# Moving the per-quad score, adjacency and feature loads from the GpSimd DMA queue to the SP queue, with a later schedule for the attention steps

A Trainium2 kernel in raw Bass, reviewed for correctness before it was run.

## The reference

~~~python
import numpy as np
import jax
import jax.numpy as jnp
def _softmax(x, axis=-1):
    return jax.nn.softmax(x, axis=axis)
def _gelu(x):
    return jax.nn.gelu(x, approximate=True)
def _silu(x):
    return jax.nn.silu(x)
def _sigmoid(x):
    return jax.nn.sigmoid(x)
def _layernorm(x, axis=-1, eps=1e-05):
    m = jnp.mean(x, axis=axis, keepdims=True)
    v = jnp.var(x, axis=axis, keepdims=True)
    return (x - m) / jnp.sqrt(v + eps)
def _scatter_add(tgt, idx, src, axis=0):
    return tgt.at[idx].add(src)
def _segment_sum(src, seg, n):
    return jax.ops.segment_sum(src, seg, n)
kernel_name = 'mk_adj_preln_d2_adj_r2_15b897'
def setup_inputs(seed: int=0):
    np.random.seed(seed)
    _w = jnp.asarray
    def _rec_inputs():
        import jax
        import jax.numpy as jnp
        _gk = jax.random.key(seed)
        x = -0.001547 + 1.001 * jax.random.normal(jax.random.fold_in(_gk, 1), (64, 128, 128), jnp.float32)
        _a = jax.random.bernoulli(jax.random.fold_in(_gk, 2), 0.125, (64, 128, 128))
        _a = jnp.logical_or(_a, jnp.swapaxes(_a, -1, -2))
        _a = jnp.logical_or(_a, jnp.eye(128, dtype=bool))
        adj = _a.astype(jnp.int32)
        return (x, adj)
    x, adj = _rec_inputs()
    def _L0_gnn_setup():
        import jax, jax.numpy as jnp
        import numpy as np
        EPS = 1e-05
        NEG = jnp.float32(-9000000000000000.0)
        def _leaky(z):
            return jnp.where(z >= 0, z, 0.01 * z)
        key = jax.random.key(seed)
        ks = jax.random.split(key, 12)
        B, N, d_in, d_hid, d_out = (4, 256, 128, 128, 128)
        d_mid = d_in // 2
        s = lambda fan: 1.0 / np.sqrt(fan)
        inp = {'x': jax.random.normal(ks[0], (B, N, d_in), dtype=jnp.float32), 'A_init': jax.random.randint(ks[1], (B, N, N), 0, 2, dtype=jnp.int32), 'W1': jax.random.normal(ks[2], (d_mid, d_in), dtype=jnp.float32) * s(d_in), 'b1': jnp.zeros((d_mid,), dtype=jnp.float32), 'g1': jnp.ones((d_mid,), dtype=jnp.float32), 'be1': jnp.zeros((d_mid,), dtype=jnp.float32), 'W2': jax.random.normal(ks[3], (1, d_mid), dtype=jnp.float32) * s(d_mid), 'b2': jnp.zeros((1,), dtype=jnp.float32), 'Wg': jax.random.normal(ks[4], (d_hid, d_in), dtype=jnp.float32) * s(d_in), 'bg': jnp.zeros((d_hid,), dtype=jnp.float32), 'gg': jnp.ones((d_hid,), dtype=jnp.float32), 'beg': jnp.zeros((d_hid,), dtype=jnp.float32), 'Wt': jax.random.normal(ks[5], (d_out, d_in + d_hid), dtype=jnp.float32) * s(d_in + d_hid), 'bt': jnp.zeros((d_out,), dtype=jnp.float32)}
        return inp
    _L0_gnn_all = _L0_gnn_setup()
    _L0_gnn_in = {k: v for k, v in _L0_gnn_all.items() if k in ('W1', 'b1', 'g1', 'be1', 'W2', 'b2', 'Wg', 'bg', 'gg', 'beg', 'Wt', 'bt')}
    del _L0_gnn_all
    def _L1_gnn_setup():
        import jax, jax.numpy as jnp
        import numpy as np
        B, N, F_IN, F_OUT = (8, 1024, 128, 128)
        ALPHA = 0.2
        NEG_INF = -9000000000000000.0
        key = jax.random.key(seed)
        k1, k2, k3, k4 = jax.random.split(key, 4)
        mag = 0.1
        inputs = jax.random.normal(k1, (B, N, F_IN), dtype=jnp.float32)
        adj = jax.random.randint(k2, (B, N, N), 0, 2, dtype=jnp.int32)
        W = jax.random.uniform(k3, (F_IN, F_OUT), dtype=jnp.float32, minval=-mag, maxval=mag)
        a = jax.random.uniform(k4, (2 * F_OUT, 1), dtype=jnp.float32, minval=-mag, maxval=mag)
        return {'inputs': inputs, 'adj': adj, 'W': W, 'a': a}
    _L1_gnn_all = _L1_gnn_setup()
    _L1_gnn_in = {k: v for k, v in _L1_gnn_all.items() if k in ('W', 'a')}
    del _L1_gnn_all
    return {'x': x, 'adj': adj, 'L0_gnn_W1': _L0_gnn_in['W1'], 'L0_gnn_b1': _L0_gnn_in['b1'], 'L0_gnn_g1': _L0_gnn_in['g1'], 'L0_gnn_be1': _L0_gnn_in['be1'], 'L0_gnn_W2': _L0_gnn_in['W2'], 'L0_gnn_b2': _L0_gnn_in['b2'], 'L0_gnn_Wg': _L0_gnn_in['Wg'], 'L0_gnn_bg': _L0_gnn_in['bg'], 'L0_gnn_gg': _L0_gnn_in['gg'], 'L0_gnn_beg': _L0_gnn_in['beg'], 'L0_gnn_Wt': _L0_gnn_in['Wt'], 'L0_gnn_bt': _L0_gnn_in['bt'], 'L1_gnn_W': _L1_gnn_in['W'], 'L1_gnn_a': _L1_gnn_in['a']}
def reference(x, adj, L0_gnn_W1, L0_gnn_b1, L0_gnn_g1, L0_gnn_be1, L0_gnn_W2, L0_gnn_b2, L0_gnn_Wg, L0_gnn_bg, L0_gnn_gg, L0_gnn_beg, L0_gnn_Wt, L0_gnn_bt, L1_gnn_W, L1_gnn_a):
    import jax
    import jax.numpy as jnp
    def _L0_gnn_ref(x, A_init, W1, b1, g1, be1, W2, b2, Wg, bg, gg, beg, Wt, bt):
        import jax, jax.numpy as jnp
        import numpy as np
        EPS = 1e-05
        NEG = jnp.float32(-9000000000000000.0)
        def _leaky(z):
            return jnp.where(z >= 0, z, 0.01 * z)
        D = jnp.abs(x[:, :, None, :] - x[:, None, :, :])
        h = jnp.einsum('bijc,oc->bijo', D, W1) + b1
        m = jnp.mean(h, axis=(0, 1, 2))
        v = jnp.mean((h - m) ** 2, axis=(0, 1, 2))
        h = (h - m) / jnp.sqrt(v + EPS) * g1 + be1
        h = _leaky(h)
        s = jnp.einsum('bijo,uo->biju', h, W2)[..., 0] + b2[0]
        s = jnp.where(A_init > 0, s, NEG)
        A = jax.nn.softmax(s, axis=-1)
        y = jnp.einsum('bij,bjc->bic', A, x)
        y = y @ Wg.T + bg
        mg = jnp.mean(y, axis=(0, 1))
        vg = jnp.mean((y - mg) ** 2, axis=(0, 1))
        y = (y - mg) / jnp.sqrt(vg + EPS) * gg + beg
        y = _leaky(y)
        out = jnp.concatenate([x, y], axis=2) @ Wt.T + bt
        return out
    def _L1_gnn_ref(inputs, adj, W, a):
        import jax, jax.numpy as jnp
        import numpy as np
        B, N, F_IN, F_OUT = (8, 1024, 128, 128)
        ALPHA = 0.2
        NEG_INF = -9000000000000000.0
        h = jnp.einsum('bnf,fo->bno', inputs, W)
        attn_self = h @ a[:F_OUT]
        attn_neigh = h @ a[F_OUT:]
        dense = attn_self + jnp.swapaxes(attn_neigh, 1, 2)
        dense = jnp.where(dense >= 0, dense, ALPHA * dense)
        attention = jnp.where(adj > 0, dense, NEG_INF)
        attention = jax.nn.softmax(attention, axis=1)
        h_prime = jnp.einsum('bnm,bmo->bno', attention, h)
        return jax.nn.elu(h_prime)
    h = jnp.maximum(_layernorm(x, axis=-1), 0.0)
    x = x + _L0_gnn_ref(h, adj, L0_gnn_W1, L0_gnn_b1, L0_gnn_g1, L0_gnn_be1, L0_gnn_W2, L0_gnn_b2, L0_gnn_Wg, L0_gnn_bg, L0_gnn_gg, L0_gnn_beg, L0_gnn_Wt, L0_gnn_bt)
    h = jnp.maximum(_layernorm(x, axis=-1), 0.0)
    x = x + _L1_gnn_ref(h, adj, L1_gnn_W, L1_gnn_a)
    return x
_drawn_inputs = setup_inputs
def setup_inputs(seed=0):
    import zlib
    import numpy as np
    out = dict(_drawn_inputs(seed))
    spreads = {'L0_gnn_b1': (0.0, 0.8),
     'L0_gnn_g1': (1.0, 0.2),
     'L0_gnn_be1': (0.0, 0.405),
     'L0_gnn_bg': (0.0, 0.8),
     'L0_gnn_gg': (1.0, 0.2),
     'L0_gnn_beg': (0.0, 0.1),
     'L0_gnn_bt': (0.0, 0.1)}
    factors = {}
    for name, (base, spread) in spreads.items():
        noise = np.random.default_rng([zlib.crc32(name.encode()), seed]).standard_normal(out[name].shape)
        drawn = base * np.exp(spread * noise) if base else spread * noise
        out[name] = jnp.asarray(drawn.astype(out[name].dtype))
    for name, factor in factors.items():
        out[name] = (out[name] * factor).astype(out[name].dtype)
    return out
~~~

## The kernel before

This version passed the check below.

Parts that the change does not touch are left out, as marked.

~~~python
from contextlib import ExitStack
import numpy as np
import concourse.bass as bass
from concourse import mybir
F32 = mybir.dt.float32
I32 = mybir.dt.int32
ALU = mybir.AluOpType
ACT = mybir.ActivationFunctionType
AX = mybir.AxisListType
B, N, C = 64, 128, 128
MID = 64
EPS = 1e-5
NEG = -9e15
SLOPE0, SLOPE1 = 0.01, 0.2
QUAD = 4
NQ = B // QUAD
PAIRS = float(B * N * N)
BLK = 8
NBLK = N // BLK
WIDE = 1024
BANK = 512
DIAG = 5
LAST = 8
CHUNKS = [[k, NBLK - 2 - k] for k in range(7)] + [[7]]
CHUNKS.insert(DIAG, None)
NCH = len(CHUNKS)
TILES = [2] * LAST + [1]
FLAT = sum(TILES) * BANK
PER = 2 * NCH
ROUNDS = 5
ROUND_END = [1, 3, 5, 7, 8]
SLOTS = 6
RECT = 2
LAG1 = 1
LAG = 3
KEEP = (0, 1, 3, 4, 6, 7)
KEPT = [k for k in range(PER) if k % NCH in KEEP]
PLAIN = [k for k in range(PER) if k % NCH not in KEEP]
NK, NP = len(KEPT), len(PLAIN)
PLAIN_SLOTS = NP // 2
ZRING = 4
LRING = 6
NR = 2 * ROUNDS
ROUND_ENDS = [e + NCH * c for c in range(2) for e in ROUND_END]
def strip(block):
    return BLK * (block + 1), N - BLK * (block + 1)
def two_layers(nc, x, adj, adj_t, w1, w1_tt, wg_t, wt1_t, wt2_t, l1_w, l1_wt, cols, bt_rows,
               ident_in, fold_in, half_in, out):
    flat = nc.dram_tensor("score_rows", [B, FLAT], F32, kind="Internal").ap()
    kept_dram = nc.dram_tensor("kept_products", [NQ, NK, 128, 2 * BANK], F32, kind="Internal").ap()
# ... lines 51 to 54 left out
    with ExitStack() as ctx:
        def sb(name, shape, dt=F32):
            return ctx.enter_context(nc.sbuf_tensor(name, shape, dt))
        def sem(name):
            return ctx.enter_context(nc.semaphore(name))
# ... lines 60 to 106 left out
        psum = ctx.enter_context(nc.psum_tensor("psum", [128, 8, BANK], F32))
# ... lines 108 to 144 left out
        row_ready = sem("row_ready")
        rows_stored = [sem("rows_stored0"), sem("rows_stored1")]
        s_up_clear = sem("s_up_clear")
        s_in = sem("s_in")
        adj_in = sem("adj_in")
        hq_in = sem("hq_in")
        diag_set = sem("diag_set")
        s_half_ready = sem("s_half_ready")
        mask_ready = sem("mask_ready")
        s_sum = sem("s_sum")
        s_masked = sem("s_masked")
# ... lines 156 to 160 left out
        prob_tr_ready = sem("prob_tr_ready")
        mixed = sem("mixed")
        mix_ready = sem("mix_ready")
        y_mm = sem("y_mm")
# ... lines 165 to 183 left out
        def group(g):
            return h_nat[:, 16 * g:16 * g + 16, :]
        def sq_tile(g):
            return diff[g][:, :, :].rearrange("p a (b c) -> p (a b) c", c=C)
# ... lines 188 to 196 left out
        def rounds_before(i, k):
            back = 0
            if k < 0:
                k += PER
                back = 1
            return (i - back) * NR + next(n for n, e in enumerate(ROUND_ENDS) if k <= e) + 1
        def ended(i, k, lag, depth):
            m = k - lag
            if m >= 0:
                return [(i, ROUND_ENDS.index(m))] if m in ROUND_ENDS else []
            return [(i - 1, ROUND_ENDS.index(m + PER))] if depth > 0 and m + PER in ROUND_ENDS else []
        def att_steps(table, i, k, depth):
            found = []
            if k in table and depth > 0:
                found.append((table[k], i - 1))
            if k + PER in table and depth > 1:
                found.append((table[k + PER], i - 2))
            return found
        def att_rest(table):
            return [(table[p], NQ - 2) for p in sorted(table) if p >= PER] + [(table[p], NQ - 1) for p in sorted(table)]
        @block.sync
        def _(sp):
            for g in range(4):
                sp.dma_start(h_nat[:, 16 * g:16 * g + 16, :], x_n[:, 16 * g:16 * g + 16, :]).then_inc(x_in[g], 16)
            def store_rows(i, c):
                sp.wait_ge(row_ready, (i * 2 + c + 1) * ROUNDS)
                dst = flat[bass.ds(i * QUAD + 2 * c, 2), :]
                for q in range(4):
                    sp.dma_start(dst[:, 0:16 * BANK].rearrange("b (r q x) -> b r q x", q=4, x=BANK)[:, :, q, :],
                                 s_row[c][32 * q:32 * q + 2, 0:4, :]).then_inc(rows_stored[c], 16)
                sp.dma_start(dst[:, 16 * BANK:FLAT], s_row[c][0:2, 4, :]).then_inc(rows_stored[c], 16)
            def store_kept(i):
                for n in range(NK):
                    sp.wait_ge(prod_free, chunk_at(i, KEPT[n]) + 1)
                    sp.dma_start(kept_dram[bass.ds(i, 1), n, :, :].rearrange("a p x -> p (a x)"),
                                 kept[n % ZRING][:, :]).then_inc(kept_stored[n % ZRING], 16)
            store_kept(0)
            with sp.Fori(1, NQ) as i:
                store_kept(i)
            for z in range(ZRING):
                sp.wait_ge(kept_stored[z], NQ * NK // ZRING * 16)
            sp.wait_ge(kept_counted, NQ * NK)
            sp.wait_ge(prod_ready[0], NQ * PER)
            def load_kept(i, n, depth):
                if depth > 0 or n >= LRING:
                    back, m = (0, n - LRING) if n >= LRING else (1, n - LRING + NK)
                    sp.wait_ge(round_done, rounds_before(i - back, KEPT[m]))
                sp.dma_start(loaded[n % LRING][:, :],
                             kept_dram[bass.ds(i, 1), n, :, :].rearrange("a p x -> p (a x)"))\
                  .then_inc(kept_in[n % LRING], 16)
            def graphs(i, depth):
                for n in range(NK):
                    if n == 2 and depth > 0:
                        store_rows(i - 1, 0)
                    if n == 8 and depth > 0:
                        store_rows(i - 1, 1)
                    load_kept(i, n, depth)
            graphs(0, 0)
            graphs(1, 1)
            with sp.Fori(2, NQ) as i:
                graphs(i, 2)
            store_rows(NQ - 1, 0)
            store_rows(NQ - 1, 1)
            final["sync"](sp, x_n, out_n, adj_tn, h_nat, h_tr, y_ready)
        @block.gpsimd
        def _(pool):
            nc.gpsimd.memset(minus_half[:, :], -0.5)
            nc.gpsimd.memset(ones[:, :], 1.0)
            nc.gpsimd.memset(w2_rows[:, :], 0.0)
            nc.gpsimd.memset(keep_rows[:, :], 0.0)
            nc.gpsimd.memset(lin_rows[:, :, :], 0.0).then_inc(consts_set, 1)
            nc.gpsimd.memset(s_up[:, :, :], 0.0).then_inc(s_up_clear, 1)
            pool.wait_ge(consts_set, 1)
            for g in range(4):
                pool.wait_ge(var_ready, g + 1)
                nc.gpsimd.tensor_tensor(ln_rstd(g), ln_var(g), minus_half[:, 0:16], ALU.pow).then_inc(rstd_ready, 1)
            pool.wait_ge(stat_var, 1)
            nc.gpsimd.tensor_tensor(sc(11), sc(10), minus_half[:, 0:1], ALU.pow).then_inc(stat_rstd, 1)
            def load_scores(i, first):
                for c in range(2):
                    pool.wait_ge(rows_stored[c], (i + 1) * 5 * 16)
                if not first:
                    pool.wait_ge(s_half_ready, i)
                else:
                    pool.wait_ge(s_up_clear, 1)
                src = flat[bass.ds(i * QUAD, QUAD), :]
                for k, blocks in enumerate(CHUNKS):
                    at = k * WIDE
                    if blocks is None:
                        pool.dma_start(s_dg[:, :, :], src[:, at:at + WIDE].rearrange("b (p j) -> p b j", j=BLK))\
                          .then_inc(s_in, 16)
                        continue
                    for blk in blocks:
                        j0, n = strip(blk)
                        pool.dma_start(s_up[BLK * blk:BLK * blk + BLK, :, j0:N],
                                     src[:, at:at + BLK * n].rearrange("b (p j) -> p b j", j=n))\
                          .then_inc(s_in, 16)
                        at += BLK * n
            def load_graphs(i, first):
                if not first:
                    pool.wait_ge(mask_ready, i)
                    pool.wait_ge(mixed, i)
                pool.dma_start(adj_sb[:, :, :], adj_n[:, bass.ds(i * QUAD, QUAD), :]).then_inc(adj_in, 16)
                pool.dma_start(h_q[:, :, :], h_nat[:, bass.ds(i * QUAD, QUAD), :]).then_inc(hq_in, 16)
            def assemble(i):
                pool.wait_ge(s_in, (i + 1) * 16 * 16)
                if not isinstance(i, int) or i > 0:
                    pool.wait_ge(s_sum, i)
                nc.gpsimd.tensor_tensor(s_all[:, :, :].rearrange("p b (k j) -> p b k j", j=BLK),
                                        s_dg[:, :, :].unsqueeze(2).broadcast_to([N, QUAD, NBLK, BLK]),
                                        half[:, :, :].unsqueeze(1).broadcast_to([N, QUAD, NBLK, BLK]),
                                        ALU.mult).then_inc(diag_set, 1)
                pool.wait_ge(adj_in, (i + 1) * 16)
                if not isinstance(i, int) or i > 0:
                    pool.wait_ge(s_masked, i)
                pool.wait_ge(diag_set, i + 1)
                nc.gpsimd.tensor_tensor(s_all[:, :, :], s_all[:, :, :], s_up[:, :, :], ALU.add)\
                  .then_inc(s_half_ready, 1)
                nc.gpsimd.tensor_scalar(mneg[:, :, :], adj_sb[:, :, :], 0.0, NEG, ALU.is_le, ALU.mult)\
                  .then_inc(mask_ready, 1)
            pool.wait_ge(weights_in, 16 * 12)
            load_graphs(0, True)
            load_scores(0, True)
            assemble(0)
            with pool.Fori(1, NQ) as i:
                load_graphs(i, False)
                load_scores(i, False)
                assemble(i)
            pool.wait_ge(bn2_var, 1)
            nc.gpsimd.tensor_tensor(bag[:, 3:4], bag[:, 2:3], minus_half[:, 0:1], ALU.pow).then_inc(bn2_rstd, 1)
            final["gpsimd"](pool, bt_sb, minus_half)
        @block.scalar
        def _(act):
            for t, src in ((w1_sb, w1), (w1tt_sb, w1_tt), (wg_sb, wg_t), (wt1_sb, wt1_t), (wt2_sb, wt2_t),
                           (l1w_sb, l1_w), (l1wt_sb, l1_wt), (col, cols), (bt_sb, bt_rows),
                           (ident, ident_in), (fold, fold_in)):
                act.dma_start(t[:, :], src).then_inc(weights_in, 16)
            act.dma_start(half[:, :, :], half_in).then_inc(weights_in, 16)
            for g in range(4):
                act.wait_ge(centred, g + 1)
                nc.scalar.activation(sq_tile(g), group(g), ACT.Square).then_inc(squared, 1)
                if g > 0:
                    act.wait_ge(turned, g)
                    nc.scalar.copy(h_tr[:, 16 * g - 16:16 * g, :], tr_tile(g - 1)).then_inc(h_tr_ready, 1)
            act.wait_ge(turned, 4)
            nc.scalar.copy(h_tr[:, 48:64, :], tr_tile(3)).then_inc(h_tr_ready, 1)
            def absolute(phase, i, k):
                n = WIDE if k % NCH != LAST else BANK
                at, slot = diff_place(phase, i, k)
                act.wait_ge(diff_ready[phase], at + 1)
                tile = diff[slot][:, :, 0:n]
                acc = sum_d[:, bass.ds(i * NP + PLAIN.index(k), 1)] if phase == 0 and k in PLAIN else None
                nc.scalar.activation(tile, tile, ACT.Abs, accum_out=acc).then_inc(abs_ready[phase], 1)
            def take(i, k, depth):
                t = TILES[k % NCH]
                act.wait_ge(prod_ready[0], chunk_at(i, k) + 1)
                tile = prod[k % 3][:, 0:t, :]
                if k in PLAIN:
                    nc.scalar.activation(tile, tile, ACT.Square, bias=sc(0),
                                         accum_out=sum_q[:, bass.ds(i * NP + PLAIN.index(k), 1)]).then_inc(prod_free, 1)
                    return
                n = KEPT.index(k)
# ... lines 359 to 362 left out
            def pass1_body(i, first):
                for k in range(PER):
                    absolute(0, i, k)
                    if k > 0:
                        if first and k - 1 == PLAIN[0]:
                            act.wait_ge(shift_ready, 1)
                        take(i, k - 1, 0 if first else 1)
                    elif not first:
                        take(i - 1, PER - 1, 1)
            pass1_body(0, True)
            with act.Fori(1, NQ) as i:
                pass1_body(i, False)
            take(NQ - 1, PER - 1, 1)
            def rectify(i, k, depth):
                t = TILES[k % NCH]
                if depth > 0 or k >= SLOTS:
                    act.wait_ge(round_done, rounds_before(i, k - SLOTS))
                if k in PLAIN:
                    p = PLAIN.index(k)
                    act.wait_ge(prod_ready[1], i * NP + p + 1)
                    src = prod[p % 2][:, 0:t, :].rearrange("p a b -> p (a b)")
                else:
                    n = KEPT.index(k)
                    act.wait_ge(kept_in[n % LRING], (i * (NK // LRING) + n // LRING + 1) * 16)
                    src = loaded[n % LRING][:, :]
                nc.scalar.activation(relu[k % SLOTS][:, 0:t * BANK], src, ACT.Relu, bias=sc(14), scale=sc(12))\
                  .then_inc(relu_ready, 1)
            def exps(i):
                act.wait_ge(s_shifted, i + 1)
                nc.scalar.activation(prob[:, :, :], s_all2[:, :, :], ACT.Exp).then_inc(exp_done, 1)
            def pass2_body(i, depth):
                for k in range(PER):
                    if k in PLAIN:
                        absolute(1, i, k)
                    if k >= RECT:
                        rectify(i, k - RECT, depth)
                    elif depth > 0:
                        rectify(i - 1, k - RECT + PER, depth - 1)
                    for step, j in att_steps({16: exps}, i, k, depth):
                        step(j)
            act.wait_ge(pass2_ready, 1)
            pass2_body(0, 0)
            pass2_body(1, 1)
            with act.Fori(2, NQ) as i:
                pass2_body(i, 2)
            for k in range(PER - RECT, PER):
                rectify(NQ - 1, k, 2)
            exps(NQ - 1)
            act.wait_ge(bn2_ready, 1)
            final["scalar"](act, bag, h_nat, h_tr)
        @block.tensor
        def _(pe):
            pe.wait_ge(weights_in, 16 * 12)
            nc.tensor.matmul(psum[:, 0, 0:1], l1wt_sb[:, :], A1, start=True, stop=True)
            nc.tensor.matmul(psum[:, 0, 1:2], l1wt_sb[:, :], A2, start=True, stop=True).then_inc(wa_mm, 1)
            pe.wait_ge(wa_ready, 1)
            for g in range(4):
                pe.wait_ge(h_ready, g + 1)
                if g >= 2:
                    pe.wait_ge(h_tr_ready, g - 1)
                for b in range(16):
                    last = nc.tensor.transpose(tr_tile(g)[:, b // 4, 128 * (b % 4):128 * (b % 4) + 128],
                                               h_nat[:, 16 * g + b, :], ident[:, :])
                last.then_inc(turned, 1)
            pe.wait_ge(h_tr_ready, 4)
            def products(phase, i, k):
                at, slot = diff_place(phase, i, k)
                n = k % 3 if phase == 0 else PLAIN.index(k) % 2
                pe.wait_ge(abs_ready[phase], at + 1)
                for t in range(TILES[k % NCH]):
                    for g in range(2):
                        last = nc.tensor.matmul(prod[n][MID * g:MID * g + MID, t, :], w1tt_sb[:, 0:MID],
                                                diff[slot][:, g, t * BANK:t * BANK + BANK],
                                                start=True, stop=True)
                last.then_inc(prod_ready[phase], 1)
            def pass1_body(i, first):
                for k in range(PER):
                    if not (first and k < 3):
                        pe.wait_ge(prod_free, chunk_at(i, k) - 2)
                    products(0, i, k)
                    if first and k == PLAIN[0]:
                        nc.tensor.matmul(score[0][:, 0:1], w1tt_sb[:, :], sum_d[:, 0:1],
                                         start=True, stop=True).then_inc(shift_mm, 1)
            pass1_body(0, True)
            with pe.Fori(1, NQ) as i:
                pass1_body(i, False)
            pe.wait_ge(stat_sums, 1)
            nc.tensor.matmul(score[0][:, 1:2], w1tt_sb[:, :], sc(3), start=True, stop=False)
            nc.tensor.matmul(score[0][:, 1:2], fold[:, :], sc(22), start=False, stop=True)
            nc.tensor.matmul(score[0][:, 2:3], fold[:, :], sc(6), start=True, stop=True).then_inc(stat_mm, 1)
            pe.wait_ge(stat_lin, 1)
            nc.tensor.matmul(score[0][:, 3:4], w1_sb[:, :], st[0:MID, 16:17], start=True, stop=True)
            nc.tensor.matmul(score[0][:, 4:5], ones[:, :], st[0:MID, 17:18], start=True, stop=True).then_inc(stat_lin_mm, 1)
            pe.wait_ge(pass2_ready, 1)
            def parts(done):
                c, r = divmod(done, ROUNDS)
                return [(q, c * NCH + (4 * r + q) // 2, q % 2) for q in range(4 if r < ROUNDS - 1 else 1)]
            def slopes(i, done, depth):
                if depth > 0 or done >= 2:
# ... lines 462 to 464 left out
                for g in range(2):
                    for q, k, t in tiles:
                        if k in PLAIN:
                            slot = diff_place(1, 0, k)[1]
                            last = nc.tensor.matmul(bank[32 * q:32 * q + 32, :], lin_rows[:, g, :],
                                                    diff[slot][:, g, t * BANK:t * BANK + BANK],
                                                    start=(g == 0), stop=False)
                        elif g == 0:
                            n = KEPT.index(k)
                            if t == 0:
                                pe.wait_ge(kept_in[n % LRING], (i * (NK // LRING) + n // LRING + 1) * 16)
                            last = nc.tensor.matmul(bank[32 * q:32 * q + 32, :], keep_rows[:, :],
                                                    loaded[n % LRING][:, t * BANK:t * BANK + BANK],
                                                    start=True, stop=False)
                last.then_inc(lin_done, 1)
            def scores(i, done):
                pe.wait_ge(relu_ready, chunk_at(i, ROUND_ENDS[done]) + 1)
                for q, k, t in parts(done):
                    last = nc.tensor.matmul(score[done % 2][32 * q:32 * q + 32, :], w2_rows[:, :],
                                            relu[k % SLOTS][:, t * BANK:t * BANK + BANK], start=False, stop=True)
                last.then_inc(round_done, 1)
            def att_sum(i):
                pe.wait_ge(s_half_ready, i + 1)
                for b in range(QUAD):
                    nc.tensor.matmul(att[0][:, b, :], ident[:, :], s_all[:, b, :], start=True, stop=False)
                    last = nc.tensor.matmul(att[0][:, b, :], s_all[:, b, :], ident[:, :], start=False, stop=True)
                last.then_inc(s_sum, 1)
            def att_turn(i):
                pe.wait_ge(prob_ready, i + 1)
                for b in range(QUAD):
                    last = nc.tensor.transpose(att[1][:, b, :], prob[:, b, :], ident[:, :])
                last.then_inc(prob_turned, 1)
            def att_mix(i):
                pe.wait_ge(prob_tr_ready, i + 1)
                pe.wait_ge(hq_in, (i + 1) * 16)
                for b in range(QUAD):
                    last = nc.tensor.matmul(att[0][:, b, :], h_q[:, b, :], prob_tr[:, b, :], start=True, stop=True)
                last.then_inc(mixed, 1)
            def att_out(i):
                pe.wait_ge(mix_ready, i + 1)
                nc.tensor.matmul(psum[:, 5, :], wg_sb[:, :], mix[:, :, :].rearrange("p b n -> p (b n)"),
                                 start=True, stop=True).then_inc(y_mm, 1)
            ATT = {13: att_sum, 18: att_turn, 20: att_mix, 22: att_out}
            def pass2_body(i, depth):
                for k in range(PER):
                    if k in PLAIN:
                        p = PLAIN.index(k)
                        if depth > 0 or p >= 2:
                            back, m = (0, p - 2) if p >= 2 else (1, p - 2 + NP)
                            pe.wait_ge(relu_ready, chunk_at(i - back, PLAIN[m]) + 1)
                        products(1, i, k)
                    for j, done in ended(i, k, LAG, depth):
                        scores(j, done)
                    for j, done in ended(i, k, LAG1, depth):
                        slopes(j, done, depth)
                    for step, j in att_steps(ATT, i, k, depth):
                        step(j)
            pass2_body(0, 0)
            pass2_body(1, 1)
            with pe.Fori(2, NQ) as i:
                pass2_body(i, 2)
            for k in range(LAG):
                for j, done in ended(NQ, k, LAG, 2):
                    scores(j, done)
                if k < LAG1:
                    for j, done in ended(NQ, k, LAG1, 2):
                        slopes(j, done, 2)
            for step, j in att_rest(ATT):
                step(j)
            final["tensor"](pe, wt1_sb, wt2_sb, l1w_sb, w1a, w2a, ident)
        @block.vector
        def _(dve):
# ... lines 537 to 541 left out
            def centre(g):
                dve.wait_ge(x_in[g], 16)
                dve.wait_ge(dve_ln, ln_step(nc.vector.tensor_reduce(ln_sum(g), group(g), AX.X, ALU.add)))
                dve.wait_ge(dve_ln, ln_step(nc.vector.tensor_scalar(ln_sum(g), ln_sum(g), 1.0 / C, None, ALU.mult)))
                nc.vector.tensor_tensor(group(g), group(g), bcast(ln_sum(g), C), ALU.subtract).then_inc(centred, 1)
            def scale(g):
# ... lines 548 to 563 left out
            def differences(phase, i, k, depth):
                at, slot = diff_place(phase, i, k)
                if phase == 0 and (depth > 0 or k >= SLOTS):
                    dve.wait_ge(prod_ready[0], at - SLOTS + 1)
                elif phase == 1 and (depth > 0 or k >= NCH):
                    dve.wait_ge(lin_done, rounds_before(i, k - NCH))
                c, m = divmod(k, NCH)
                tile = diff[slot]
                two = h_tr[:, bass.ds(i * QUAD + 2 * c, 2), :]
                if CHUNKS[m] is None:
                    for g in range(2):
                        one = h_tr[:, bass.ds(i * QUAD + 2 * c + g, 1), :].rearrange("p a (k j) -> p (a k) j", j=BLK)
                        last = nc.vector.tensor_tensor(
                            tile[:, g, :].rearrange("p (k i j) -> p k i j", i=BLK, j=BLK),
                            one.unsqueeze(2).broadcast_to([C, NBLK, BLK, BLK]),
                            one.unsqueeze(3).broadcast_to([C, NBLK, BLK, BLK]), ALU.subtract)
                    last.then_inc(diff_ready[phase], 1)
                    return
                at = 0
                for blk in CHUNKS[m]:
                    j0, n = strip(blk)
                    last = nc.vector.tensor_tensor(
                        tile[:, :, at:at + BLK * n].rearrange("p a (i j) -> p a i j", j=n),
                        two[:, :, j0:N].unsqueeze(2).broadcast_to([C, 2, BLK, n]),
                        two[:, :, j0 - BLK:j0].unsqueeze(3).broadcast_to([C, 2, BLK, n]), ALU.subtract)
                    at += BLK * n
                last.then_inc(diff_ready[phase], 1)
            def count_kept(i, k):
# ... lines 592 to 609 left out
            with dve.Fori(1, NQ) as i:
                pass1_body(i, False)
            for k in range(PER - 3, PER):
                if k in KEPT:
# ... lines 614 to 630 left out
            then(nc.vector.bn_aggr(st[:, 20:22], kept_st[:, :, :, :].rearrange("p n t s -> p (n t s)")))
            nc.vector.tensor_scalar(sc(22), sc(20), kept_n, None, ALU.mult)
            then(nc.vector.tensor_tensor(sc(23), sc(20), sc(0), ALU.add))
            then(nc.vector.tensor_tensor(sc(23), sc(23), sc(23), ALU.mult))
            then(nc.vector.tensor_tensor(sc(23), sc(23), sc(21), ALU.add))
            nc.vector.scalar_tensor_tensor(sc(6), sc(23), kept_n, sc(6), ALU.mult, ALU.add).then_inc(stat_sums, 1)
            dve.wait_ge(stat_mm, 1)
            then(nc.vector.tensor_scalar(sc(7), score[0][:, 1:2], 1.0 / PAIRS, None, ALU.mult))
            then(nc.vector.tensor_tensor(sc(8), sc(7), sc(0), ALU.add))
            then(nc.vector.tensor_tensor(sc(9), sc(8), sc(8), ALU.mult))
            then(nc.vector.scalar_tensor_tensor(sc(9), score[0][:, 2:3], 1.0 / PAIRS, sc(9), ALU.mult, ALU.subtract))
            nc.vector.tensor_scalar(sc(10), sc(9), EPS, None, ALU.add).then_inc(stat_var, 1)
            dve.wait_ge(stat_rstd, 1)
            then(nc.vector.tensor_tensor(sc(12), sc(11), G1, ALU.mult))
# ... lines 645 to 647 left out
            then(nc.vector.tensor_tensor(sc(14), sc(14), BE1, ALU.add))
            then(nc.vector.tensor_scalar(sc(15), W2, SLOPE0, None, ALU.mult))
            then(nc.vector.tensor_tensor(sc(16), sc(15), sc(12), ALU.mult))
            nc.vector.tensor_tensor(sc(17), sc(15), sc(14), ALU.mult).then_inc(stat_lin, 1)
            for g in range(2):
                part = slice(MID * g, MID * g + MID)
                nc.vector.tensor_scalar(w2_rows[part, g:g + 1], col[part, 3:4], 1.0 - SLOPE0, None, ALU.mult)
                nc.vector.tensor_copy(keep_rows[part, g:g + 1], st[part, 16:17])
            dve.wait_ge(stat_lin_mm, 1)
# ... lines 657 to 660 left out
            def evacuate(i, done, depth):
                c, r = divmod(done, ROUNDS)
                dve.wait_ge(round_done, i * NR + done + 1)
                if depth > 0:
                    dve.wait_ge(rows_stored[c], i * 80)
                p = 128 if r < ROUNDS - 1 else 32
                nc.vector.tensor_copy(s_row[c][0:p, r, :], score[done % 2][0:p, :]).then_inc(row_ready, 1)
            def link(i, n, ins):
                ins.then_inc(dve_att, 1)
                dve.wait_ge(dve_att, i * 4 + n)
            def att_scores(i):
                dve.wait_ge(s_sum, i + 1)
                dve.wait_ge(mask_ready, i + 1)
                nc.vector.scalar_tensor_tensor(s_all2[:, :, :], att[0], sc(18), mneg[:, :, :], ALU.add, ALU.add)\
                  .then_inc(s_masked, 1)
                dve.wait_ge(s_masked, i + 1)
                link(i, 1, nc.vector.tensor_reduce(rows[:, 0, :], s_all2[:, :, :], AX.X, ALU.max))
                nc.vector.tensor_tensor(s_all2[:, :, :], s_all2[:, :, :], bcast(rows[:, 0, :], N), ALU.subtract)\
                  .then_inc(s_shifted, 1)
            def att_norm(i):
                dve.wait_ge(exp_done, i + 1)
                link(i, 2, nc.vector.tensor_reduce(rows[:, 1, :], prob[:, :, :], AX.X, ALU.add))
                link(i, 3, nc.vector.reciprocal(rows[:, 2, :], rows[:, 1, :]))
                nc.vector.tensor_tensor(prob[:, :, :], prob[:, :, :], bcast(rows[:, 2, :], N), ALU.mult)\
                  .then_inc(prob_ready, 1)
            def att_copy(i):
                dve.wait_ge(prob_turned, i + 1)
                nc.vector.tensor_copy(prob_tr[:, :, :], att[1]).then_inc(prob_tr_ready, 1)
            def att_mix(i):
                dve.wait_ge(mixed, i + 1)
                nc.vector.tensor_copy(mix[:, :, :], att[0]).then_inc(mix_ready, 1)
            def att_y(i):
                dve.wait_ge(y_mm, i + 1)
                y = h_nat[:, bass.ds(i * QUAD, QUAD), :]
                link(i, 4, nc.vector.tensor_scalar(y, att[1], BG, None, ALU.add))
                nc.vector.bn_stats(bst[:, bass.ds(i, 1), :].rearrange("p a s -> p (a s)"),
                                   y.rearrange("p b n -> p (b n)")).then_inc(y_ready, 1)
            ATT = {17: att_scores, 20: att_norm, 22: att_copy, 24: att_mix, 26: att_y}
            AHEAD = 3
            def pass2_body(i, depth):
                for k in range(PER):
                    if k in PLAIN:
                        differences(1, i, k, depth)
                    for j, done in ended(i, k, LAG + AHEAD, depth):
                        evacuate(j, done, depth if k >= LAG + AHEAD else depth - 1)
                    for step, j in att_steps(ATT, i, k, depth):
                        step(j)
            pass2_body(0, 0)
            pass2_body(1, 1)
            with dve.Fori(2, NQ) as i:
                pass2_body(i, 2)
            for k in range(LAG + AHEAD):
                for j, done in ended(NQ, k, LAG + AHEAD, 2):
                    evacuate(j, done, 2)
            for step, j in att_rest(ATT):
                step(j)
            def then2(n, ins):
                ins.then_inc(bn2, 1)
                dve.wait_ge(bn2, n)
            dve.wait_ge(y_ready, NQ)
            then2(1, nc.vector.bn_aggr(bag[:, 0:2], bst[:, :, :].rearrange("p q s -> p (q s)")))
            nc.vector.tensor_scalar(bag[:, 2:3], bag[:, 1:2], EPS, None, ALU.add).then_inc(bn2_var, 1)
            dve.wait_ge(bn2_rstd, 1)
            then2(2, nc.vector.tensor_tensor(bag[:, 4:5], bag[:, 3:4], GG, ALU.mult))
            then2(3, nc.vector.tensor_tensor(bag[:, 5:6], bag[:, 0:1], bag[:, 4:5], ALU.mult))
            nc.vector.tensor_tensor(bag[:, 6:7], BEG, bag[:, 5:6], ALU.subtract).then_inc(bn2_ready, 1)
            final["vector"](dve, h_nat, bn2_ready)
def final_tiles(nc, sb, sem, diff, relu, psum):
    NS = 4
    NI = B // (4 * NS)
# ... lines 731 to 753 left out
    def graphs(i, q):
        return bass.ds((i * NS + q) * 4, 4)
    def flat(t):
        return t.rearrange("p b n -> p (b n)")
    def loop(eng, body):
        body(0, True)
        with eng.Fori(1, NI) as i:
            body(i, False)
    def sync(sp, x_n, out_n, adj_tn, h_nat, h_tr, y_ready):
        sp.wait_ge(y_ready, NQ)
        def loads_a(i, first):
            for q in range(NS):
                if not first:
                    sp.wait_ge(x1_ready, at(i - 1, q))
                    sp.wait_ge(o_mm, at(i - 1, q))
                sp.dma_start(X[q], x_n[:, graphs(i, q), :]).then_inc(x_in2[q], 16)
                sp.dma_start(H[q], h_tr[:, graphs(i, q), :]).then_inc(h_in2[q], 16)
        def stores_a(i):
            for q in range(NS):
                sp.wait_ge(x1_ready, at(i, q))
                sp.dma_start(h_nat[:, graphs(i, q), :], X1[q]).then_inc(x1_kept[q], 16)
        loads_a(0, True)
        with sp.Fori(1, NI) as i:
            loads_a(i, False)
            stores_a(i - 1)
        stores_a(NI - 1)
# ... lines 780 to 782 left out
        def loads_b(i, first):
            for q in range(NS):
                if not first:
                    sp.wait_ge(att_mm, at(i - 1, q))
                    sp.wait_ge(mask_set, at(i - 1, q))
# ... lines 788 to 798 left out
        for q in range(NS):
            sp.wait_ge(out_stored[q], 16 * NI)
    def gpsimd(pool, bt_sb, minus_half):
        def body_a(i, first):
            for q in range(NS):
                pool.wait_ge(x_in2[q], (i + 1) * 16)
                nc.gpsimd.tensor_tensor(X[q], X[q], bt_sb[:, :].unsqueeze(1).broadcast_to([128, 4, 128]),
                                        ALU.add).then_inc(x_bt, 1)
            for q in range(NS):
                pool.wait_ge(var2_ready, at(i, q))
                nc.gpsimd.tensor_tensor(small[:, q, 3, :], small[:, q, 2, :], minus_half[:, 0:4], ALU.pow)\
                  .then_inc(rstd2_ready, 1)
        loop(pool, body_a)
    def scalar(act, bag, h_nat, h_tr):
        def body_a(i, first):
            for q in range(NS):
# ... lines 815 to 891 left out
    def vector(dve, h_nat, bn2_ready):
        LINKS_A, LINKS_B = 3, 5
# ... lines 894 to 962 left out
def kernel(**inputs):
# ... lines 964 to 986 left out
    aps = [nc.dram_tensor(k, v.shape, mybir.dt.from_np(v.dtype), kind="ExternalInput").ap() for k, v in arrays.items()]
    out = nc.dram_tensor("out", (B, N, C), F32, kind="ExternalOutput").ap()
# ... lines 989 to 992 left out
~~~

## The change

The score reloads and the adjacency and `h_q` loads leave the GpSimd queue and are issued by SP, between the reloads of kept products. Each trip of `graphs` stores the previous quad's rows, loads its adjacency and features at `n == 6`, then spreads the nine score chunks over `n` = 7 to 11. GpSimd keeps only `assemble`. To give the scores time to arrive, every attention step on ScalarE, TensorE and VectorE moves nine chunks later, and the epilogue gains `exps(NQ - 2)`.

~~~diff
--- before.py
+++ after.py
@@ -224,8 +224,35 @@
                 for q in range(4):
                     sp.dma_start(dst[:, 0:16 * BANK].rearrange("b (r q x) -> b r q x", q=4, x=BANK)[:, :, q, :],
                                  s_row[c][32 * q:32 * q + 2, 0:4, :]).then_inc(rows_stored[c], 16)
                 sp.dma_start(dst[:, 16 * BANK:FLAT], s_row[c][0:2, 4, :]).then_inc(rows_stored[c], 16)
+            def load_scores(i, chunks, first):
+                if 0 in chunks:
+                    for c in range(2):
+                        sp.wait_ge(rows_stored[c], (i + 1) * 5 * 16)
+                    if not first:
+                        sp.wait_ge(s_half_ready, i)
+                    else:
+                        sp.wait_ge(s_up_clear, 1)
+                src = flat[bass.ds(i * QUAD, QUAD), :]
+                for k in chunks:
+                    at = k * WIDE
+                    if CHUNKS[k] is None:
+                        sp.dma_start(s_dg[:, :, :], src[:, at:at + WIDE].rearrange("b (p j) -> p b j", j=BLK))\
+                          .then_inc(s_in, 16)
+                        continue
+                    for blk in CHUNKS[k]:
+                        j0, n = strip(blk)
+                        sp.dma_start(s_up[BLK * blk:BLK * blk + BLK, :, j0:N],
+                                     src[:, at:at + BLK * n].rearrange("b (p j) -> p b j", j=n))\
+                          .then_inc(s_in, 16)
+                        at += BLK * n
+            def load_graphs(i, first):
+                if not first:
+                    sp.wait_ge(mask_ready, i)
+                    sp.wait_ge(mixed, i)
+                sp.dma_start(adj_sb[:, :, :], adj_n[:, bass.ds(i * QUAD, QUAD), :]).then_inc(adj_in, 16)
+                sp.dma_start(h_q[:, :, :], h_nat[:, bass.ds(i * QUAD, QUAD), :]).then_inc(hq_in, 16)
             def store_kept(i):
                 for n in range(NK):
                     sp.wait_ge(prod_free, chunk_at(i, KEPT[n]) + 1)
                     sp.dma_start(kept_dram[bass.ds(i, 1), n, :, :].rearrange("a p x -> p (a x)"),
@@ -247,17 +274,22 @@
             def graphs(i, depth):
                 for n in range(NK):
                     if n == 2 and depth > 0:
                         store_rows(i - 1, 0)
-                    if n == 8 and depth > 0:
+                    if n == 6 and depth > 0:
                         store_rows(i - 1, 1)
+                        load_graphs(i - 1, depth == 1)
+                    if n > 6 and depth > 0:
+                        load_scores(i - 1, range(2 * (n - 7), min(2 * (n - 6), NCH)), depth == 1)
                     load_kept(i, n, depth)
             graphs(0, 0)
             graphs(1, 1)
             with sp.Fori(2, NQ) as i:
                 graphs(i, 2)
             store_rows(NQ - 1, 0)
             store_rows(NQ - 1, 1)
+            load_graphs(NQ - 1, False)
+            load_scores(NQ - 1, range(NCH), False)
             final["sync"](sp, x_n, out_n, adj_tn, h_nat, h_tr, y_ready)
         @block.gpsimd
         def _(pool):
             nc.gpsimd.memset(minus_half[:, :], -0.5)
@@ -271,34 +303,8 @@
                 pool.wait_ge(var_ready, g + 1)
                 nc.gpsimd.tensor_tensor(ln_rstd(g), ln_var(g), minus_half[:, 0:16], ALU.pow).then_inc(rstd_ready, 1)
             pool.wait_ge(stat_var, 1)
             nc.gpsimd.tensor_tensor(sc(11), sc(10), minus_half[:, 0:1], ALU.pow).then_inc(stat_rstd, 1)
-            def load_scores(i, first):
-                for c in range(2):
-                    pool.wait_ge(rows_stored[c], (i + 1) * 5 * 16)
-                if not first:
-                    pool.wait_ge(s_half_ready, i)
-                else:
-                    pool.wait_ge(s_up_clear, 1)
-                src = flat[bass.ds(i * QUAD, QUAD), :]
-                for k, blocks in enumerate(CHUNKS):
-                    at = k * WIDE
-                    if blocks is None:
-                        pool.dma_start(s_dg[:, :, :], src[:, at:at + WIDE].rearrange("b (p j) -> p b j", j=BLK))\
-                          .then_inc(s_in, 16)
-                        continue
-                    for blk in blocks:
-                        j0, n = strip(blk)
-                        pool.dma_start(s_up[BLK * blk:BLK * blk + BLK, :, j0:N],
-                                     src[:, at:at + BLK * n].rearrange("b (p j) -> p b j", j=n))\
-                          .then_inc(s_in, 16)
-                        at += BLK * n
-            def load_graphs(i, first):
-                if not first:
-                    pool.wait_ge(mask_ready, i)
-                    pool.wait_ge(mixed, i)
-                pool.dma_start(adj_sb[:, :, :], adj_n[:, bass.ds(i * QUAD, QUAD), :]).then_inc(adj_in, 16)
-                pool.dma_start(h_q[:, :, :], h_nat[:, bass.ds(i * QUAD, QUAD), :]).then_inc(hq_in, 16)
             def assemble(i):
                 pool.wait_ge(s_in, (i + 1) * 16 * 16)
                 if not isinstance(i, int) or i > 0:
                     pool.wait_ge(s_sum, i)
@@ -314,14 +320,10 @@
                   .then_inc(s_half_ready, 1)
                 nc.gpsimd.tensor_scalar(mneg[:, :, :], adj_sb[:, :, :], 0.0, NEG, ALU.is_le, ALU.mult)\
                   .then_inc(mask_ready, 1)
             pool.wait_ge(weights_in, 16 * 12)
-            load_graphs(0, True)
-            load_scores(0, True)
             assemble(0)
             with pool.Fori(1, NQ) as i:
-                load_graphs(i, False)
-                load_scores(i, False)
                 assemble(i)
             pool.wait_ge(bn2_var, 1)
             nc.gpsimd.tensor_tensor(bag[:, 3:4], bag[:, 2:3], minus_half[:, 0:1], ALU.pow).then_inc(bn2_rstd, 1)
             final["gpsimd"](pool, bt_sb, minus_half)
@@ -397,17 +399,18 @@
                     if k >= RECT:
                         rectify(i, k - RECT, depth)
                     elif depth > 0:
                         rectify(i - 1, k - RECT + PER, depth - 1)
-                    for step, j in att_steps({16: exps}, i, k, depth):
+                    for step, j in att_steps({25: exps}, i, k, depth):
                         step(j)
             act.wait_ge(pass2_ready, 1)
             pass2_body(0, 0)
             pass2_body(1, 1)
             with act.Fori(2, NQ) as i:
                 pass2_body(i, 2)
             for k in range(PER - RECT, PER):
                 rectify(NQ - 1, k, 2)
+            exps(NQ - 2)
             exps(NQ - 1)
             act.wait_ge(bn2_ready, 1)
             final["scalar"](act, bag, h_nat, h_tr)
         @block.tensor
@@ -503,9 +506,9 @@
             def att_out(i):
                 pe.wait_ge(mix_ready, i + 1)
                 nc.tensor.matmul(psum[:, 5, :], wg_sb[:, :], mix[:, :, :].rearrange("p b n -> p (b n)"),
                                  start=True, stop=True).then_inc(y_mm, 1)
-            ATT = {13: att_sum, 18: att_turn, 20: att_mix, 22: att_out}
+            ATT = {22: att_sum, 27: att_turn, 29: att_mix, 31: att_out}
             def pass2_body(i, depth):
                 for k in range(PER):
                     if k in PLAIN:
                         p = PLAIN.index(k)
@@ -694,9 +697,9 @@
                 y = h_nat[:, bass.ds(i * QUAD, QUAD), :]
                 link(i, 4, nc.vector.tensor_scalar(y, att[1], BG, None, ALU.add))
                 nc.vector.bn_stats(bst[:, bass.ds(i, 1), :].rearrange("p a s -> p (a s)"),
                                    y.rearrange("p b n -> p (b n)")).then_inc(y_ready, 1)
-            ATT = {17: att_scores, 20: att_norm, 22: att_copy, 24: att_mix, 26: att_y}
+            ATT = {26: att_scores, 29: att_norm, 31: att_copy, 33: att_mix, 35: att_y}
             AHEAD = 3
             def pass2_body(i, depth):
                 for k in range(PER):
                     if k in PLAIN:
~~~

## The check

The check is the build for the chip, then a run in the instruction-level simulator with its race detector on. The run must end, and the outputs must be finite and agree with the reference within bounds. The ways it can end:

A. it passes
B. a data race: two accesses to the same memory (SBUF, PSUM or DRAM) that nothing orders, a PSUM bank conflict among them
C. a semaphore race: a wait that different increments can meet, or an increment or clear that is not ordered with a wait and can change what the wait sees
D. deadlock or hang: instructions wait on each other for ever, whether the build finds the cycle, the simulator stops, or the run times out
E. NaN or inf turns up in an output or on the way
F. wrong values: finite, but they differ from the reference by more than the check allows
G. a read of memory that was never written or still holds another tile's data, or an access out of bounds
H. the build refuses the kernel: no space, an operand or instruction that the hardware rules do not allow, or a check of the builder such as low-precision accumulation
I. the chip stops the program with an error

## The review, before the run

**Constants.** PER = 18, NK = 12, LRING = 6 and NR = 10. KEPT = 0,1,3,4,6,7,9,10,12,13,15,16. ROUND_ENDS = 1,3,5,7,8,10,12,14,16,17.

**SP order against TensorE order (greatest risk).** SP runs its stream in order, so its new waits now sit in front of `load_kept`. In trip i at `n == 6`, SP runs `store_rows(i - 1, 1)`, then `load_graphs(i - 1, depth == 1)`, then `load_kept(i, 6, depth)`.

Trip 1 is harmless because `first` is true and `load_graphs` has no waits. In trip 2, `load_graphs(1, False)` executes `sp.wait_ge(mixed, 1)`, so `att_mix(0)` must have finished.

`att_mix` has table position 29. `att_steps` runs key k + PER for quad i - 2, so `att_mix(0)` runs in TensorE trip 2 at k = 11. Within a step the order is products, `scores`, `slopes`, then attention.

At k = 11, `ended(2, 11, LAG1, 2)` gives m = 10, which is ROUND_ENDS index 5, so `slopes(2, 5, 2)` comes first. `parts(5)` has c = 1 and r = 0, which gives chunks 9, 9, 10, 10. Both are kept chunks, with n = 6 and n = 7.

For chunk 9 it waits `kept_in[0]` for (2·2 + 1 + 1)·16 = 96. Two trips give 64, load n = 0 of trip 2 gives 80, and only load n = 6 of trip 2 gives 96. SP issues that load after the `mixed` wait.

The cycle is closed:
- SP waits for `mixed` ≥ 1 before `load_kept(2, 6)`.
- TensorE waits for `load_kept(2, 6)` before `att_mix(0)`.

Nothing else increments either semaphore. In the old version the `mixed` wait sat on GpSimd, and `att_mix` ran at k = 2 (position 20), so this loop did not exist.

**Does an earlier wait stop it first?** `store_rows(0, 1)` in trip 1 needs VectorE trip 1, k = 5, and TensorE k = 2. Loads n = 0..5 suffice for both. `load_scores(0, …)` waits for SP's own stores (80 per half) and `s_up_clear`, and completes. In trip 2, `att_sum(0)` at k = 4 has its `assemble(0)`. `exps` at ScalarE k = 7, `att_scores` at VectorE k = 8, `att_norm` at 11 and `att_copy` at 13 need score rounds only up to index 3, whose last kept chunk is n = 5. The machine therefore reaches the cycle in trip 2.

**Counts, safe.** Ranges (0,2), (2,4), (4,6), (6,8), (8,9) cover nine chunks and 16 DMAs, matching `s_in` (i + 1)·16·16. `adj_in` and `hq_in` get one 16 per quad. `exps(NQ - 2)` and `exps(NQ - 1)` match `att_rest`.

**Buffer reuse, safe.**
- `s_up` and `s_dg` are refilled after `s_half_ready`, `adj_sb` after `mask_ready`, and `h_q` after `mixed`.
- The first `h_q` read of `h_nat` follows SP's wait on `prod_ready[0]` for all of pass 1, which lies behind `h_tr_ready` and `h_ready`.
- `flat` is read only after both `rows_stored` reach 80 per quad.

**PSUM, safe.** `att[0]` is reused by `att_sum` after `att_out` has waited for `mix_ready`. `att[1]` is reused by `att_turn` after `prob_ready`, which follows `att_y` on VectorE. The uniform shift of nine keeps that order.

**Build.** The Trainium skill's "DMA: Bandwidth & Descriptors" allows casts only on GpSimd-issued DMAs. The declaration of `adj_sb` is not shown. `I32` is defined but unused in the visible code, so an int32 tile is likely and no cast is expected. Descriptor counts are far below the HWDGE limit.

**Numerics.** The arithmetic is unchanged.

**Least trust:** `load_graphs(i - 1, depth == 1)` at `n == 6`, ahead of `load_kept` for chunks 9 and 10. It would have to come after load n = 7, or `att_mix` would have to run before `slopes(i, 5)`.

A 1%, B 1%, C 1%, D 94%, E 0.5%, F 0.5%, G 0.5%, H 1%, I 0.5%.

Forecast: D.

## The result

The version deadlocked.

~~~text
DeadlockException: Deadlock detected!
simulate(): machine quiescent with 23 timeline(s) still parked — deadlock:
  core 0 I-1535: parked on SemWait { wait: SyncWait { sync_type: semaphore, id: 128, ant_name: Some("kept_in0"), wait_mode: sem_ge_reg, wait_value: None, wait_reg: Some("Activation_tmp_1532") }, receive_overhead_ns: 8 }
  core 0 I-1537: parked on DeviceAcquire { device: Engine { engine: Activation, component: WAIT_STAGE }, role: OTHER, parts: DeviceParts { mask: 65535, mode: 0 } }
  core 0 I-2605: parked on DeviceAcquire { device: Engine { engine: PE, component: WAIT_STAGE }, role: OTHER, parts: DeviceParts { mask: 65535, mode: 0 } }
  core 0 I-2605: parked on SemWait { wait: SyncWait { sync_type: semaphore, id: 128, ant_name: Some("kept_in0"), wait_mode: sem_ge_reg, wait_value: None, wait_reg: Some("PE_tmp_2602") }, receive_overhead_ns: 29 }
  core 0 I-2606: parked on DeviceAcquire { device: Engine { engine: PE, component: WAIT_STAGE }, role: OTHER, parts: DeviceParts { mask: 65535, mode: 0 } }
  core 0 I-2608: parked on DeviceAcquire { device: Engine { engine: PE, component: WAIT_STAGE }, role: OTHER, parts: DeviceParts { mask: 65535, mode: 0 } }
  core 0 I-2609: parked on DeviceAcquire { device: Engine { engine: PE, component: WAIT_STAGE }, role: OTHER, parts: DeviceParts { mask: 65535, mode: 0 } }
  core 0 I-2612: parked on DeviceAcquire { device: Engine { engine: PE, component: WAIT_STAGE }, role: OTHER, parts: DeviceParts { mask: 65535, mode: 0 } }
  core 0 I-4066: parked on SemWait { wait: SyncWait { sync_type: semaphore, id: 165, ant_name: Some("mixed"), wait_mode: sem_ge_reg, wait_value: None, wait_reg: Some("DVE_tmp_3879") }, receive_overhead_ns: 7 }
  core 0 I-4068: parked on DeviceAcquire { device: Engine { engine: DVE, component: WAIT_STAGE }, role: OTHER, parts: DeviceParts { mask: 65535, mode: 0 } }
  core 0 I-4694: parked on SemWait { wait: SyncWait { sync_type: semaphore, id: 165, ant_name: Some("mixed"), wait_mode: sem_ge_reg, wait_value: None, wait_reg: Some("SP_tmp_271") }, receive_overhead_ns: 0 }
  core 0 I-894: parked on SemWait { wait: SyncWait { sync_type: semaphore, id: 151, ant_name: Some("s_in"), wait_mode: sem_ge_reg, wait_value: None, wait_reg: Some("Pool_tmp_891") }, receive_overhead_ns: 8 }
  Core 0: SP waits for PE, PE waits for SP.
  The program has branches, so an instruction said to be still to come may never run.
[cut]
~~~

## The repair

A later version passed the same check. Against the failing version:

~~~diff
--- before.py
+++ after.py
@@ -240,23 +240,25 @@
                         sp.dma_start(s_dg[:, :, :], src[:, at:at + WIDE].rearrange("b (p j) -> p b j", j=BLK))\
                           .then_inc(s_in, 16)
                         continue
                     for blk in CHUNKS[k]:
                         j0, n = strip(blk)
                         sp.dma_start(s_up[BLK * blk:BLK * blk + BLK, :, j0:N],
                                      src[:, at:at + BLK * n].rearrange("b (p j) -> p b j", j=n))\
                           .then_inc(s_in, 16)
                         at += BLK * n
-            def load_graphs(i, first):
+            def load_adj(i, first):
                 if not first:
                     sp.wait_ge(mask_ready, i)
+                sp.dma_start(adj_sb[:, :, :], adj_n[:, bass.ds(i * QUAD, QUAD), :]).then_inc(adj_in, 16)
+            def load_h(i, first):
+                if not first:
                     sp.wait_ge(mixed, i)
-                sp.dma_start(adj_sb[:, :, :], adj_n[:, bass.ds(i * QUAD, QUAD), :]).then_inc(adj_in, 16)
                 sp.dma_start(h_q[:, :, :], h_nat[:, bass.ds(i * QUAD, QUAD), :]).then_inc(hq_in, 16)
             def store_kept(i):
                 for n in range(NK):
                     sp.wait_ge(prod_free, chunk_at(i, KEPT[n]) + 1)
                     sp.dma_start(kept_dram[bass.ds(i, 1), n, :, :].rearrange("a p x -> p (a x)"),
                                  kept[n % ZRING][:, :]).then_inc(kept_stored[n % ZRING], 16)
             store_kept(0)
             with sp.Fori(1, NQ) as i:
                 store_kept(i)
@@ -271,30 +273,33 @@
                 sp.dma_start(loaded[n % LRING][:, :],
                              kept_dram[bass.ds(i, 1), n, :, :].rearrange("a p x -> p (a x)"))\
                   .then_inc(kept_in[n % LRING], 16)
             def graphs(i, depth):
                 for n in range(NK):
                     if n == 2 and depth > 0:
                         store_rows(i - 1, 0)
                     if n == 6 and depth > 0:
                         store_rows(i - 1, 1)
-                        load_graphs(i - 1, depth == 1)
+                        load_adj(i - 1, depth == 1)
                     if n > 6 and depth > 0:
                         load_scores(i - 1, range(2 * (n - 7), min(2 * (n - 6), NCH)), depth == 1)
                     load_kept(i, n, depth)
+                if depth > 0:
+                    load_h(i - 1, depth == 1)
             graphs(0, 0)
             graphs(1, 1)
             with sp.Fori(2, NQ) as i:
                 graphs(i, 2)
             store_rows(NQ - 1, 0)
             store_rows(NQ - 1, 1)
-            load_graphs(NQ - 1, False)
+            load_adj(NQ - 1, False)
             load_scores(NQ - 1, range(NCH), False)
+            load_h(NQ - 1, False)
             final["sync"](sp, x_n, out_n, adj_tn, h_nat, h_tr, y_ready)
         @block.gpsimd
         def _(pool):
             nc.gpsimd.memset(minus_half[:, :], -0.5)
             nc.gpsimd.memset(ones[:, :], 1.0)
             nc.gpsimd.memset(w2_rows[:, :], 0.0)
             nc.gpsimd.memset(keep_rows[:, :], 0.0)
             nc.gpsimd.memset(lin_rows[:, :, :], 0.0).then_inc(consts_set, 1)
             nc.gpsimd.memset(s_up[:, :, :], 0.0).then_inc(s_up_clear, 1)
~~~

## Which parts matter

Each of these was run through the same check:

- the repair without its part at lines 284 to 284 (from `graphs(0, 0)`) of the failing version: deadlocked, as before

## Why

**The fault.** The change moves `load_graphs` from the GpSimd stream to the SP stream. It places it at `n == 6`, in front of that trip's `load_kept(i, n, depth)`. Inside it stands `sp.wait_ge(mixed, i)`. SP runs in order, so from trip 2 on the kept-product loads from n = 6 are held behind that wait.

The same change moves TensorE's `att_mix` from position 20 to 29 (`29: att_mix`). With PER = 18, it now runs two trips later at k = 11, where it used to run at k = 2.

**Order of events in trip 2.**
- Trip 1 calls `load_graphs(0, True)`, which waits for nothing.
- In trip 2, SP issues kept loads n = 0 to 5, then `load_graphs(1, False)` waits for `mixed` ≥ 1. Only `att_mix(0)` makes that increment.
- TensorE reaches k = 11. `pass2_body` runs `slopes` before the attention steps. `ended(2, 11, LAG1, 2)` yields round 5, whose tiles are chunks 9 and 10, that is n = 6 and 7.
- For n = 6, TensorE needs `kept_in[0]` at (2·2 + 1 + 1)·16 = 96. Trips 0 and 1 gave 64 and load n = 0 gave 16, so it stands at 80.
- The missing 16 is `load_kept(2, 6)`, which follows SP's `mixed` wait. `att_mix(0)` follows `slopes` on TensorE. Neither wait can end.

**Against the message.** The tool reports "SP waits for PE, PE waits for SP." with SP parked on `mixed` and PE on `kept_in0`. The other parked engines are victims. ScalarE waits on `kept_in0` in `rectify` for chunk 9. VectorE waits on `mixed` in its own `att_mix(0)`, at its k = 15. Pool waits on `s_in` in `assemble(1)`, because the scores of quad 1 sit further down the SP stream.

**The repair.** It splits `load_graphs`. `load_adj` keeps only the `mask_ready` wait and stays at `n == 6`. That wait closes no cycle: `mask_ready` ≥ 1 comes from `assemble(0)`, whose scores were loaded in trip 1.

`load_h` carries the `mixed` wait and runs after all twelve kept loads of the trip. The last of these, n = 11, waits only for the round holding chunk 7, which TensorE finishes at k = 10. SP can therefore issue n = 6 and 7 before it needs `att_mix`, and TensorE passes k = 11. This removes the cycle; no wait is dropped and `h_q` is still protected.

In the epilogue no kept load remains behind the wait. By reading, the order there plays no part in this cycle (not run).

**What the parts run shows.** Without the insertion before `graphs(0, 0)`, which is the in-loop call of `load_h`, the kernel still deadlocked. By reading, that is another stall: `att_mix(0)` waits for `hq_in` ≥ 16, and the only remaining `load_h` lies in the epilogue. That run shows that this call cannot be left out of the repair. It does not test where the `mixed` wait must stand.

**Not settled.** No run tried the wait at other places. By the arithmetic, any place in the same trip after load n = 7 would do (not run). The waits are held in registers, so the tool prints no values and no trip; both are counted from the code. Whether only one of the two moves, the load or the attention positions, would have deadlocked alone was not run.

## On a chip

Yes, it would hang on a chip too, since each of the two in-order engine streams waits on a semaphore that only an instruction behind the other's wait can bring to its count. This rests on the code and on the Trainium skill's "Debugging Trainium Hangs", which names an unsatisfiable set of semaphore waits as a cause of kernel hangs; no chip run is shown.

## The review in hindsight

The forecast was right, and so was the cause. The deciding step was to place `att_mix(0)` at TensorE trip 2, k = 11, and then to ask what TensorE runs before it in that same step: "so `slopes(2, 5, 2)` comes first". Counting `kept_in[0]` to 96 against 80 then tied that wait to the one load behind SP's `mixed` wait. The tool names exactly those two semaphores for SP and PE.

The check "Does an earlier wait stop it first?" was also worth its space, because it showed that the other engines get far enough for the cycle to close in trip 2.

One point could have been sharper. The review names the whole of `load_graphs` as the place of least trust, while only its second wait, on `mixed`, closes the cycle. The repair leaves the adjacency load and its `mask_ready` wait at `n == 6`.

## What to carry to other kernels

When a load moves from one engine's queue to another's, its waits move too, and they now hold back everything later in the new stream. For each moved wait, find the instruction that raises it, list what that engine must pass first, and check that none of it needs, directly or through another engine, something issued behind the moved wait. When a software-pipelined step is shifted in the same change, recount its trip and position, and read the order of the steps within that position. Where a helper holds several waits, judge each by itself; here only one had to move.
